# TensorE issue order in the three graph-convolution layers, with filler matmuls at the start of the later layers

A Trainium2 kernel in raw Bass, reviewed for correctness before it was run.

## The reference

~~~python
import numpy as np
import jax
import jax.numpy as jnp
def _softmax(x, axis=-1):
    return jax.nn.softmax(x, axis=axis)
def _gelu(x):
    return jax.nn.gelu(x, approximate=True)
def _silu(x):
    return jax.nn.silu(x)
def _sigmoid(x):
    return jax.nn.sigmoid(x)
def _layernorm(x, axis=-1, eps=1e-05):
    m = jnp.mean(x, axis=axis, keepdims=True)
    v = jnp.var(x, axis=axis, keepdims=True)
    return (x - m) / jnp.sqrt(v + eps)
def _scatter_add(tgt, idx, src, axis=0):
    return tgt.at[idx].add(src)
def _segment_sum(src, seg, n):
    return jax.ops.segment_sum(src, seg, n)
kernel_name = 'mk_gnn_resnorm_d2_gnn_r64_092025'
def setup_inputs(seed: int=0):
    np.random.seed(seed)
    _w = jnp.asarray
    def _rec_inputs():
        import jax
        import jax.numpy as jnp
        _gk = jax.random.key(seed)
        x = -0.0003713 + 1 * jax.random.normal(jax.random.fold_in(_gk, 1), (50000, 256), jnp.float32)
        src = jax.random.randint(jax.random.fold_in(_gk, 2), (12500,), 0, 50000, jnp.int32)
        dst = jnp.minimum((50000 * jax.random.uniform(jax.random.fold_in(_gk, 3), (12500,)) ** 2.0).astype(jnp.int32), 49999)
        _o = jnp.argsort(dst, stable=True)
        src = src[_o]
        dst = dst[_o]
        return (x, src, dst)
    x, src, dst = _rec_inputs()
    def _L0_gnn_setup():
        import jax, jax.numpy as jnp
        import numpy as np
        N_NODES = 50000
        N_EDGES = 25000
        H_SIZE = 256
        HEADS = 8
        HEAD_DIM = H_SIZE // HEADS
        NEG_SLOPE = 0.2
        key = jax.random.key(seed)
        k_x, k_e, k_w, k_as, k_ad, k_b = jax.random.split(key, 6)
        x = jax.random.normal(k_x, (N_NODES, H_SIZE), dtype=jnp.float32)
        edge_index = jax.random.randint(k_e, (2, N_EDGES), 0, N_NODES, dtype=jnp.int64)
        scale = 1.0 / np.sqrt(H_SIZE)
        W = jax.random.normal(k_w, (H_SIZE, HEADS, HEAD_DIM), dtype=jnp.float32) * scale
        att_src = jax.random.normal(k_as, (HEADS, HEAD_DIM), dtype=jnp.float32) * scale
        att_dst = jax.random.normal(k_ad, (HEADS, HEAD_DIM), dtype=jnp.float32) * scale
        bias = jnp.zeros((H_SIZE,), dtype=jnp.float32)
        return {'x': x, 'edge_index': edge_index, 'W': W, 'att_src': att_src, 'att_dst': att_dst, 'bias': bias}
    _L0_gnn_all = _L0_gnn_setup()
    _L0_gnn_in = {k: v for k, v in _L0_gnn_all.items() if k in ('W', 'att_src', 'att_dst', 'bias')}
    del _L0_gnn_all
    def _L1_gnn_setup():
        import jax, jax.numpy as jnp
        import numpy as np
        N_NODES = 20000
        N_EDGES = 5000
        D = 256
        N_LAYERS = 3
        BN_EPS = 1e-05
        key = jax.random.key(seed)
        ks = jax.random.split(key, 5)
        x = jax.random.normal(ks[0], (N_NODES, D), dtype=jnp.float32)
        src = jax.random.randint(ks[1], (N_EDGES,), 0, N_NODES)
        dst = jax.random.randint(ks[2], (N_EDGES,), 0, N_NODES)
        scale = 1.0 / np.sqrt(D)
        thetas = jax.random.normal(ks[3], (N_LAYERS, D, D), dtype=jnp.float32) * scale
        phis = jax.random.normal(ks[4], (N_LAYERS, D, D), dtype=jnp.float32) * scale
        gammas = jnp.ones((N_LAYERS, D), dtype=jnp.float32)
        betas = jnp.zeros((N_LAYERS, D), dtype=jnp.float32)
        return {'x': x, 'src': src, 'dst': dst, 'thetas': thetas, 'phis': phis, 'gammas': gammas, 'betas': betas}
    _L1_gnn_all = _L1_gnn_setup()
    _L1_gnn_in = {k: v for k, v in _L1_gnn_all.items() if k in ('thetas', 'phis', 'gammas', 'betas')}
    del _L1_gnn_all
    return {'x': x, 'src': src, 'dst': dst, 'L0_gnn_W': _L0_gnn_in['W'], 'L0_gnn_att_src': _L0_gnn_in['att_src'], 'L0_gnn_att_dst': _L0_gnn_in['att_dst'], 'L0_gnn_bias': _L0_gnn_in['bias'], 'L1_gnn_thetas': _L1_gnn_in['thetas'], 'L1_gnn_phis': _L1_gnn_in['phis'], 'L1_gnn_gammas': _L1_gnn_in['gammas'], 'L1_gnn_betas': _L1_gnn_in['betas']}
def reference(x, src, dst, L0_gnn_W, L0_gnn_att_src, L0_gnn_att_dst, L0_gnn_bias, L1_gnn_thetas, L1_gnn_phis, L1_gnn_gammas, L1_gnn_betas):
    import jax
    import jax.numpy as jnp
    def _L0_gnn_ref(x, edge_index, W, att_src, att_dst, bias):
        import jax, jax.numpy as jnp
        import numpy as np
        N_NODES = 50000
        N_EDGES = 25000
        H_SIZE = 256
        HEADS = 8
        HEAD_DIM = H_SIZE // HEADS
        NEG_SLOPE = 0.2
        N = x.shape[0]
        h = jnp.einsum('nf,fhd->nhd', x, W)
        a_src = jnp.sum(h * att_src, axis=-1)
        a_dst = jnp.sum(h * att_dst, axis=-1)
        src = edge_index[0]
        dst = edge_index[1]
        e = jax.nn.leaky_relu(a_src[src] + a_dst[dst], NEG_SLOPE)
        e_max = jax.ops.segment_max(e, dst, num_segments=N)
        e_exp = jnp.exp(e - e_max[dst])
        denom = jax.ops.segment_sum(e_exp, dst, num_segments=N)
        alpha = e_exp / (denom[dst] + 1e-16)
        msg = h[src] * alpha[:, :, None]
        out = jax.ops.segment_sum(msg, dst, num_segments=N)
        out = out.reshape(N, -1) + bias
        return jax.nn.relu(out)
    def _L1_gnn_ref(x, src, dst, thetas, phis, gammas, betas):
        import jax, jax.numpy as jnp
        import numpy as np
        N_NODES = 20000
        N_EDGES = 5000
        D = 256
        N_LAYERS = 3
        BN_EPS = 1e-05
        N = x.shape[0]
        for l in range(thetas.shape[0]):
            xi = x[src]
            xj = x[dst]
            e = jax.nn.relu((xj - xi) @ thetas[l].T + xi @ phis[l].T)
            agg = jax.ops.segment_max(e, src, num_segments=N)
            agg = jnp.where(agg < -1e+30, 0.0, agg)
            mu = agg.mean(axis=0)
            var = agg.var(axis=0)
            x = jax.nn.relu((agg - mu) * jax.lax.rsqrt(var + BN_EPS) * gammas[l] + betas[l])
        return x
    edge_index = jnp.stack([src, dst])
    x = _layernorm(x + _L0_gnn_ref(x, edge_index, L0_gnn_W, L0_gnn_att_src, L0_gnn_att_dst, L0_gnn_bias), axis=-1)
    x = _layernorm(x + _L1_gnn_ref(x, src, dst, L1_gnn_thetas, L1_gnn_phis, L1_gnn_gammas, L1_gnn_betas), axis=-1)
    return x
_drawn_inputs = setup_inputs
def setup_inputs(seed=0):
    import zlib
    import numpy as np
    out = dict(_drawn_inputs(seed))
    spreads = {'L0_gnn_bias': (0.0, 0.1), 'L1_gnn_gammas': (1.0, 0.2), 'L1_gnn_betas': (0.0, 0.1)}
    factors = {'L0_gnn_att_src': 2.667, 'L0_gnn_att_dst': 6.821}
    for name, (base, spread) in spreads.items():
        noise = np.random.default_rng([zlib.crc32(name.encode()), seed]).standard_normal(out[name].shape)
        drawn = base * np.exp(spread * noise) if base else spread * noise
        out[name] = jnp.asarray(drawn.astype(out[name].dtype))
    for name, factor in factors.items():
        out[name] = (out[name] * factor).astype(out[name].dtype)
    return out
~~~

## The kernel before

This version passed the check below.

Parts that the change does not touch are left out, as marked.

~~~python
from contextlib import ExitStack
import struct
import concourse.bass as bass
from concourse import mybir
from concourse.alu_op_type import AluOpType as ALU
ACT = mybir.ActivationFunctionType
AX = mybir.AxisListType
F32 = mybir.dt.float32
I32 = mybir.dt.int32
P = 128
N = 50000
E = 12500
D = 256
H = 8
HD = D // H
L = 3
G = 4
SUP = G * P
NS = -(-E // SUP)
EP = NS * SUP
NC = EP // P
EPS = 1e-5
SLOPE = 0.2
BIG = 1e30
SKIP = 65536
ZERO_SLOT = EP - 1
assert E < EP and EP < P * P and N < SKIP
MID = 25000
UP = 24872
DOWN = 57895
PAD_ID = 57384
PAD_KEY = struct.unpack("<f", struct.pack("<I", ((PAD_ID - UP) << 16) | PAD_ID))[0]
IDP = 125
IDC = E // IDP
assert IDP * IDC == E and MID - UP >= 128 and DOWN - N < SKIP // 2 + DOWN
NB = P // H
BQ = EP // NB
assert NB * BQ == EP
PR = 10
PG = N // (P * PR)
PTAIL = N - PG * P * PR
PRE_RING = 4
PRE_SORT = 4
PRE_BIG = 8
assert 0 < PTAIL <= P
DENSE_RING = 7
ROOT = 16
assert ROOT * ROOT == D
def gnn(nc, x, src, dst, w, att_src, att_dst, bias, theta_t, phi_t, gammas, betas, out):
    ctx = ExitStack()
    with ctx:
        def sem(name):
            return ctx.enter_context(nc.semaphore(name))
        def sb(name, shape, dt=F32):
            return ctx.enter_context(nc.sbuf_tensor(name, shape, dt))
        same_dram = nc.dram_tensor("same", (EP,), F32).ap()
        next_dram = nc.dram_tensor("next_same", (EP,), F32).ap()
        neg_dram = nc.dram_tensor("not_same", (EP,), F32).ap()
        end_dram = nc.dram_tensor("last_of", (EP,), F32).ap()
        slot_dram = nc.dram_tensor("slot_of", (P * (-(-N // P)), 1), I32).ap()
        score_dram = nc.dram_tensor("scores", (H, EP), F32).ap()
        alpha_dram = nc.dram_tensor("alphas", (H, EP), F32).ap()
        xd_dram = nc.dram_tensor("x_dst", (EP, D), F32).ap()
        x1_dram = nc.dram_tensor("x1", (N, D), F32).ap()
        x1s_dram = nc.dram_tensor("x1_src", (EP, D), F32).ap()
        agg_dram = [nc.dram_tensor(f"agg{l}", (EP, D), F32).ap() for l in range(L - 1)]
        big = sb("big", [P, NS * 2 * SUP])
        ARENA = 21504
        arena = sb("arena", [P, ARENA])
        def part_of(lo, n, rows=P):
            assert lo + n <= ARENA
            return arena[0:rows, lo:lo + n]
# ... lines 73 to 87 left out
        D_DST, S_SRC, D_SRC, S_DST, D_END, S_END = range(6)
        ps = ctx.enter_context(nc.psum_tensor("ps", [P, 8, 512], F32))
# ... lines 90 to 224 left out
        LISTS = 18432
# ... lines 226 to 253 left out
        MR = 3
# ... lines 255 to 267 left out
        RC = 3
# ... lines 269 to 273 left out
        sq = part_of(15360, 512)
        thp = part_of(18432, 3072).rearrange("p (l a k f) -> p l a k f", l=L, a=2, k=2)
        mask = part_of(15872, 1024).rearrange("p (b q) -> p b q", b=2)
        mask_n = part_of(16896, 1024).rearrange("p (b q) -> p b q", b=2)
# ... lines 278 to 283 left out
        FX = 4
        FT = 4
# ... lines 286 to 299 left out
        tiles_needed = sb("tiles_needed", [1, PG + 1], I32)
        def in_steps(stages, count):
            for s in range(count + max(lag for lag, _ in stages)):
                for lag, f in stages:
                    if 0 <= s - lag < count:
                        f(s - lag)
        def in_big(g):
            return PRE_SORT <= g < PRE_SORT + PRE_BIG
        def ring_use(g):
            return g if g < PRE_SORT else g - PRE_BIG
        def group_at(use):
            return use if use < PRE_SORT else use + PRE_BIG
        RING_USES = PG + 1 - PRE_BIG
        def pre_rows(g):
            if in_big(g):
                lo = NS * 2 * SUP - (PRE_SORT + PRE_BIG - g) * PR * D
                return big[:, lo:lo + PR * D].rearrange("p (r f) -> p r f", r=PR)
            return pre[:, ring_use(g) % PRE_RING, :, :]
        def loaded(e, g):
            if in_big(g):
                e.wait_ge(s_big_x[(g - PRE_SORT) * 2 // PRE_BIG], 16)
            else:
                e.wait_ge(s_rows_in[ring_use(g) % PRE_RING], 16 * (ring_use(g) // PRE_RING + 1))
        def all_stored(e):
# ... lines 324 to 327 left out
        def node_rows(g):
            if g == PG:
                return slice(PG * P * PR, N), PTAIL, 1
            return slice(g * P * PR, (g + 1) * P * PR), P, PR
        def setup_pool(pl):
            pl.memset(sort_buf[0], PAD_KEY).then_inc(s_key_pad, 1)
            pl.memset(ident[:, :], 0.0).then_inc(s_const, 1)
            pl.memset(signs[:, :, :], 1.0).then_inc(s_const, 1)
            pl.wait_ge(s_const, 2)
            pl.affine_select(out=ident[:, :], in_=ident[:, :], compare_op=ALU.not_equal, fill=1.0, base=0,
                             pattern=[[-1, P]], channel_multiplier=1).then_inc(s_const, 1)
            def flip(k, period, lo, hi):
# ... lines 340 to 364 left out
        CONST = 18
        SIGNS = 9
# ... lines 367 to 379 left out
        PARAMS = 6 * 16
# ... lines 381 to 400 left out
        ROW_PIECES = {0: (1, 0, 4), 1: (1, 4, 7), 2: (1, 7, 10), 4: (2, 0, 4), 5: (2, 4, 7), 6: (2, 7, 10), 8: (3, 0, 4), 9: (3, 4, 7), 10: (3, 7, 10)}
        turned_keys = [bank[5][:, 0:2 * P], bank[6][:, 0:2 * P]]
        def sort_dve(v):
# ... lines 404 to 449 left out
            for k in range(1, 7):
                for bit in range(k - 1, -1, -1):
                    exchange(sort_buf[cur], bit)
                flip_free(2 + k if k < 6 else 8)
                if k == 5:
                    rows_add(v, 0, 0, PR)
# ... lines 456 to 462 left out
            for k in range(8, 15):
# ... lines 464 to 474 left out
                for bit in range(5, -1, -1):
                    exchange(sort_buf[cur], bit)
            return cur
        def sort_sizes():
            n, cur, marks = 1, 0, []
# ... lines 480 to 484 left out
            for k in range(8, 15):
# ... lines 486 to 491 left out
                cur = (cur + 7) % 2
            return marks, cur
        SORT_MARKS, SORTED = sort_sizes()
        def sort_pe(pe):
            pe.wait_ge(s_const, 3)
            pe.wait_ge(s_signs, SIGNS)
            for c, k in enumerate((0, 2, 3, 4, 5, 6, 7, 8)):
                pe.transpose(bank[7][:, c:c + 1], signs[0:1, k, :], ident[0:1, 0:1]).then_inc(s_sign_col, 1)
            for i, (n, cur) in enumerate(SORT_MARKS):
                pe.wait_ge(s_sort, n)
                for k in range(2):
                    pe.transpose(turned_keys[i % 2][:, k * P:(k + 1) * P], sort_buf[cur][:, k * P:(k + 1) * P], ident[:, :]).then_inc(s_sort_turned, 1)
        def lists_dve(v):
            keys = sort_buf[SORTED].bitcast(I32)
# ... lines 506 to 532 left out
        def lists_pe(pe):
            pe.wait_ge(s_const, CONST)
            pe.wait_ge(s_decoded, 8)
            pe.matmul(bank[7][:, 8:10], shift_down[:, :], ext[:, :, P], start=True, stop=True).then_inc(s_edge_cols, 1)
            pe.matmul(bank[7][:, 10:12], shift_up[:, :], ext[:, :, 1], start=True, stop=True).then_inc(s_edge_cols, 1)
            for k in range(2):
                pe.transpose(bank[0][:, k * P:(k + 1) * P], ext[:, k, 1:P + 1], ident[:, :]).then_inc(s_lists_turned, 1)
            for k in range(2):
                pe.transpose(bank[0][:, (2 + k) * P:(3 + k) * P], low_f[:, k, :], ident[:, :]).then_inc(s_lists_turned, 1)
            pe.wait_ge(s_lists, 1)
            for k in range(2):
                pe.transpose(bank[1][:, k * P:(k + 1) * P], end_id[:, k, :], ident[:, :]).then_inc(s_lists_turned, 1)
        def lists_sync(sp):
            def put(flat, tile):
# ... lines 547 to 574 left out
        def first_pe(pe):
            pe.wait_ge(s_const, 3)
            pe.wait_ge(s_decoded, 8)
            pe.transpose(bank[4][0:1, 0:P], ext[:, 1, 1:2], ident[:, :]).then_inc(s_first_turned, 1)
        def first_dve(v):
            n = 0
# ... lines 581 to 592 left out
        SLOTS_EARLY = 11
        SLOTS_STEPS = 7
# ... lines 595 to 597 left out
        def slots_pool(pl):
            pl.wait_ge(s_idx, 3)
            pl.wait_ge(s_slot_init, 16)
            for c in range(NC):
                pl.indirect_dma_start(slot_dram[:, :], bass.IndirectOffsetOnAxis(ap=idx[:, S_END, c:c + 1], axis=0),
                                      slot_of_pos[:, c:c + 1], None, bounds_check=N - 1, oob_is_err=False).then_inc(s_slot_put, 16)
                if c == 3 * NC // 4:
                    pl.wait_ge(s_h_done, 2 * NS)
# ... lines 606 to 609 left out
        def pre_load(a, use):
            g = group_at(use)
            rows, p, r = node_rows(g)
            b, u = use % PRE_RING, use // PRE_RING
            if u:
                a.wait_ge(s_rows_stored[b], 16 * u)
            a.dma_start(pre[0:p, b, 0:r, :], x[rows, :].rearrange("(p r) f -> p r f", r=r)).then_inc(s_rows_in[b], 16)
        def big_load_sync(sp):
            n = PRE_BIG // 2
# ... lines 619 to 623 left out
        def pre_store(a, g):
            rows, p, r = node_rows(g)
            stored = s_big_stored[g - PRE_SORT] if in_big(g) else s_rows_stored[ring_use(g) % PRE_RING]
            a.wait_ge(s_pre_normed, g + 1)
            a.dma_start(x1_dram[rows, :].rearrange("(p r) f -> p r f", r=r), pre_rows(g)[0:p, 0:r, :]).then_inc(stored, 16)
        def row_bias_dve(v):
            v.wait_ge(s_bias, 16)
# ... lines 631 to 668 left out
        def newtons(g):
            return 5 * g if g <= PRE_SORT else 5 * PRE_SORT + 4 * (g - PRE_SORT)
        def rbias_dve(v):
            v.wait_ge(s_bias, 16)
# ... lines 673 to 676 left out
        def pre_stats(v, g):
            rows, p, r = node_rows(g)
            e, c = g % 2, g - PRE_SORT
            y = pre_rows(g)[0:p, 0:r, :]
# ... lines 681 to 692 left out
        def pre_std(a, g):
            rows, p, r = node_rows(g)
            e = g % 2
            a.wait_ge(s_pre_mv, g - PRE_SORT + 1)
            a.wait_ge(s_pre_newton, newtons(g - 1))
            a.activation(std[0:p, e, 0:r], mv[0:p, e, 0:r, 1], ACT.Sqrt, bias=eps_b[0:p, :]).then_inc(s_pre_std, 1)
        def pre_finish(v, g):
            rows, p, r = node_rows(g)
            b, e = g % PRE_RING, g % 2
            near, off, d = recip_ps[0:p, 0:r], offset_ps[0:p, 0:r], step[0:p, 0:r]
            v.wait_ge(s_pre_std, g + 1)
            if g >= PRE_RING:
                v.wait_ge(s_pre_normed, g - PRE_RING + 1)
            v.reciprocal(near, std[0:p, e, 0:r]).then_inc(s_pre_newton, 1)
            v.wait_ge(s_pre_newton, newtons(g) + 1)
            v.scalar_tensor_tensor(d, mv[0:p, e, 0:r, 1], EPS, near, ALU.add, ALU.mult).then_inc(s_pre_newton, 1)
            v.scalar_tensor_tensor(off, mv[0:p, e, 0:r, 0], -1.0, near, ALU.mult, ALU.mult).then_inc(s_pre_newton, 1)
            v.wait_ge(s_pre_newton, newtons(g) + 2)
            v.scalar_tensor_tensor(d, d, -0.5, near, ALU.mult, ALU.mult).then_inc(s_pre_newton, 1)
            v.wait_ge(s_pre_newton, newtons(g) + 4)
            v.scalar_tensor_tensor(inv[0:p, b, 0:r], d, 1.5, near, ALU.add, ALU.mult).then_inc(s_pre_shift, 1)
            v.scalar_tensor_tensor(shift[0:p, b, 0:r], d, 1.5, off, ALU.add, ALU.mult).then_inc(s_pre_shift, 1)
        def pre_norm(a, g):
            rows, p, r = node_rows(g)
            b = g % PRE_RING
            a.wait_ge(s_pre_shift, 2 * g + 2)
# ... lines 719 to 734 left out
        def gat_pe(pe):
            pe.wait_ge(s_weights, 8)
            pe.wait_ge(s_idx, 3)
            def turn(t):
                for n in range(4):
                    a, j = 1 - n // 2, n % 2
# ... lines 741 to 744 left out
                    for g in range(G):
                        m = pe.transpose(bank[n][:, g * P:(g + 1) * P], rows_in[:, t % 2, a, g, j * P:(j + 1) * P], ident[:, :])
                    m.then_inc(s_row_turned, 1)
            def products(t):
                par = t % 2
                pe.wait_ge(s_row_kept, 4 * t + 4)
                if t:
                    pe.wait_ge(s_score, t)
                else:
                    pe.wait_ge(s_first, 2)
                for n in range(4):
# ... lines 756 to 758 left out
                for j in range(2):
# ... lines 760 to 763 left out
                    m.then_inc(s_h_done, 1)
            in_steps([(0, turn), (1, products)], NS)
        def gat_keep(a, t):
            par = t % 2
# ... lines 768 to 804 left out
        def soft_flags_pe(pe):
            pe.wait_ge(s_score, NS)
            pe.wait_ge(s_soft_flags, 5)
            for k in range(4):
                pe.transpose(bank[4][0:1, k * P:(k + 1) * P], soft_col[:, k:k + 1], ident[:, :]).then_inc(s_soft_rows, 1)
        def soft_rows_dve(v):
            v.wait_ge(s_soft_rows, 4)
# ... lines 812 to 822 left out
        def soft_carry_pe(pe, at, rows_before, cols_before):
            pe.wait_ge(s_soft, at + 2)
            pe.transpose(bank[4][0:1, 0:P], fw[:, BQ - 1:BQ], ident[:, :]).then_inc(s_soft_rows, 1)
            pe.transpose(bank[4][0:1, P:2 * P], bw[:, 0:1], ident[:, :]).then_inc(s_soft_rows, 1)
            pe.wait_ge(s_soft, at + 4)
            pe.transpose(bank[4][:, 256:257], carry_row[:, 0, 0:P], ident[0:1, 0:1]).then_inc(s_soft_cols, 1)
            pe.transpose(bank[4][:, 257:258], carry_row[:, 1, 1:P + 1], ident[0:1, 0:1]).then_inc(s_soft_cols, 1)
        def soft_carry_dve(v, at, rows_before, cols_before, fold, merge, gate):
            v.wait_ge(s_soft_rows, rows_before + 2)
# ... lines 832 to 891 left out
        MSG_IN = 2 * 16
        def msg_dve(v):
            v.wait_ge(s_h_kept, 2 * NS)
            def sums(t):
# ... lines 896 to 902 left out
                if t:
                    v.wait_ge(s_num, 2 * t)
                else:
                    v.wait_ge(s_rows_stored[0], 16 * len(range(0, RING_USES, PRE_RING)))
                for j in range(2):
                    v.tensor_tensor_scan(num[:, par, j, :], same_b[:, b, :], al_ps[par][:, j, :],
                                         num[:, 1 - par, j, SUP - 1:SUP] if t else 0.0, ALU.mult, ALU.add).then_inc(s_num, 1)
            def rows(t):
                q = t % 4
                v.wait_ge(s_num_turned, t + 1)
# ... lines 913 to 919 left out
            def finish(t):
                if t % 2 == 0 and t < NS - 1:
                    return
                k, n = t // 2, 1 + t % 2
                part_k = slice(2 * (k % 2), 2 * (k % 2) + n)
                near, off, d = recip1_ps[:, 0:n, :], offset1_ps[:, 0:n, :], step1[:, 0:n, :]
                v.wait_ge(s_x1_std, k + 1)
                if k > 1:
                    v.wait_ge(s_x1_normed, 2 * (k - 1))
                if k:
                    v.wait_ge(s_x1_shift, 2 * k)
                v.reciprocal(near, std1[:, part_k, :]).then_inc(s_x1_newton, 1)
                v.wait_ge(s_x1_newton, 4 * k + 1)
                v.scalar_tensor_tensor(d, var1[:, part_k, :], EPS, near, ALU.add, ALU.mult).then_inc(s_x1_newton, 1)
                v.scalar_tensor_tensor(off, mean1[:, part_k, :], float(ROOT), near, ALU.mult, ALU.mult).then_inc(s_x1_newton, 1)
                v.wait_ge(s_x1_newton, 4 * k + 2)
                v.scalar_tensor_tensor(d, d, -0.5, near, ALU.mult, ALU.mult).then_inc(s_x1_newton, 1)
                v.wait_ge(s_x1_newton, 4 * k + 4)
                v.scalar_tensor_tensor(inv1[:, part_k, :], d, 1.5, near, ALU.add, ALU.mult).then_inc(s_x1_shift, 1)
                v.scalar_tensor_tensor(shift1[:, part_k, :], d, 1.5, off, ALU.add, ALU.mult).then_inc(s_x1_shift, 1)
            in_steps([(0, sums), (2, finish), (1, rows)], NS)
        def msg_pe(pe):
            pe.wait_ge(s_h_kept, 2 * NS)
            pe.wait_ge(s_const, CONST)
            def alphas(t):
# ... lines 945 to 949 left out
                for j in range(2):
                    pe.matmul(al_ps[t % 2][:, j, :], head_of[:, j, :], al[:, t % MR, :], start=True, stop=True).then_inc(s_al, 1)
            def turn(t):
                par = t % 2
                pe.wait_ge(s_num, 2 * t + 2)
                if t:
                    pe.wait_ge(s_x1_sum, G * t)
                for g in range(G):
                    for j in range(2):
                        m = pe.transpose(bank[g // 2][:, (g % 2) * D + j * P:(g % 2) * D + (j + 1) * P],
                                         num[:, par, j, g * P:(g + 1) * P], ident[:, :])
                m.then_inc(s_num_turned, 1)
            in_steps([(0, alphas), (1, turn)], NS)
        def msg_act(a):
            def stds(t):
# ... lines 965 to 971 left out
                a.wait_ge(s_x1_squares, G * (t + 1))
                if t % 2 or t == NS - 1:
                    part_k = slice(2 * (k % 2), 2 * (k % 2) + 1 + t % 2)
                    a.activation(std1[:, part_k, :], var1[:, part_k, :], ACT.Sqrt, bias=eps_b[:, :]).then_inc(s_x1_std, 1)
# ... lines 976 to 982 left out
            for t in range(NS):
                stds(t)
                if t % 2:
                    normed(t - 1)
                if t % 2 or t == NS - 1:
                    normed(t)
        def x1_pool(pl):
            all_stored(pl)
            for t in range(NS):
                pl.wait_ge(s_x1_normed, t + 1)
                for g in range(G):
                    pl.indirect_dma_start(x1_dram[:, :], bass.IndirectOffsetOnAxis(ap=idx[:, D_END, t * G + g:t * G + g + 1], axis=0),
                                          x1_big[:, t, g, :], None, bounds_check=N - 1, oob_is_err=False).then_inc(s_x1_put, 16)
            pl.wait_ge(s_x1_put, 16 * NC)
        def theta_sync(sp):
            for l in range(L):
                sp.dma_start(thp[:, l, 0, :, :], theta_t[l].rearrange("(k p) n -> p k n", p=P)).then_inc(s_theta, 16)
                sp.dma_start(thp[:, l, 1, :, :], phi_t[l].rearrange("(k p) n -> p k n", p=P)).then_inc(s_theta, 16)
        def theta_dve(v):
            v.wait_ge(s_theta, 2 * L * 16)
            for l in range(L):
                v.tensor_tensor(thp[:, l, 1, :, :], thp[:, l, 1, :, :], thp[:, l, 0, :, :], ALU.subtract).then_inc(s_phi, 1)
        turn_bank = [bank[0], bank[1]]
        far_bank = [bank[2], bank[3]]
        near_bank = [bank[4], bank[5]]
        row_bank = [bank[6], bank[7]]
        def half(j, t):
            return h_big[:, t, j, :]
        def turns_before(l, t):
            return 4 * t if l == 0 else 4 * NS + 2 * NS * (l - 1) + 2 * t
        def tiles_before(par, l, t):
            return l * (NS // 2 + 1 - par) + t // 2
        def ring_before(b, l, t):
            return l * len(range(b, NS, RC)) + t // RC
        def conv_sync(sp, l):
            def masks(t):
# ... lines 1019 to 1025 left out
            def store(t):
                sp.wait_ge(s_agg_kept, 2 * (l * NS + t) + 2)
                sp.dma_start(agg_dram[l][t * SUP:(t + 1) * SUP, :].rearrange("(g p) f -> p g f", p=P), agg_rows[:, t % 2, :, :]).then_inc(s_agg_stored[t % 2], 16)
            first = 2 if l else 0
            for s in range(first, NS + 3):
                if l < L - 1 and 0 <= s - 3:
                    store(s - 3)
                if s < (NS + 2 if l < L - 1 else NS):
                    masks(s)
            if l < L - 1:
                for par in range(2):
                    sp.wait_ge(s_agg_stored[par], 16 * tiles_before(par, l + 1, 0))
                sp.sem_inc(s_agg_ready, 1)
            if l == 0:
                for b in range(RC):
                    sp.wait_ge(s_x1s_stored[b], 16 * len(range(b, NS, RC)))
                sp.sem_inc(s_x1s_ready, 1)
        def first_pool(pl):
            for t in range(NS):
                b = t % RC
                if t >= RC:
                    pl.wait_ge(s_x1s_stored[b], 16 * (t // RC))
                    pl.wait_ge(s_conv_turned, turns_before(0, t - RC + 1))
                for a, k, got in ((1, S_DST, s_far_got), (0, S_SRC, s_near_got)):
                    for g in range(G):
                        pl.indirect_dma_start(conv_in[:, b, a, g, :], None, x1_dram[:, :],
                                              bass.IndirectOffsetOnAxis(ap=idx[:, k, t * G + g:t * G + g + 1], axis=0)).then_inc(got[b], 16)
        def later_pool(pl, l):
            pl.wait_ge(s_agg_ready, l)
            if l == 1:
                pl.wait_ge(s_x1s_ready, 1)
                pl.wait_ge(s_slot_got, 16 * G * SLOTS_EARLY)
            for t in range(NS):
                b = t % RC
                if l == 1:
                    for k in range(2):
                        if t == SLOTS_EARLY + k * SLOTS_STEPS:
                            pl.wait_ge(s_slot_late[k], 16 * G * SLOTS_STEPS)
                    for c in range(3 * t + min(t, 2), min(3 * t + min(t, 1) + 4, G * (NS - SLOTS_EARLY))):
                        slot_lookup(pl, SLOTS_EARLY * G + c, s_slot_late[c // (G * SLOTS_STEPS)])
                pl.wait_ge(s_conv_turned, turns_before(l, max(t - RC + 1, 0)))
                for g in range(G):
                    pl.indirect_dma_start(conv_in[:, b, 1, g, :], None, agg_dram[l - 1][:, :],
                                          bass.IndirectOffsetOnAxis(ap=slot[:, t * G + g:t * G + g + 1], axis=0)).then_inc(s_far_got[b], 16)
        def conv_pe(pe, l):
            if l == 0:
                pe.wait_ge(s_phi, L)
                pe.wait_ge(s_x1_sum, G * NS)
            def turn(t):
                b = t % RC
                pe.wait_ge(s_far_got[b], 64 * (ring_before(b, l, t) + 1))
                for n in range(4 if l == 0 else 2):
                    a, j = 1 - n // 2, n % 2
                    if n == 2:
                        pe.wait_ge(s_near_got[b], 64 * (t // RC + 1))
                    use = turns_before(l, t) + n
                    if use > 1:
                        pe.wait_ge(s_conv_kept, use - 1)
                    for g in range(G):
                        m = pe.transpose(turn_bank[j][:, g * P:(g + 1) * P], conv_in[:, b, a, g, j * P:(j + 1) * P], ident[:, :])
                    m.then_inc(s_conv_turned, 1)
            def far(t):
                tl, par = l * NS + t, t % 2
                for j in range(2):
                    pe.wait_ge(s_conv_kept, turns_before(l, t) + 2)
                    if tl:
                        pe.wait_ge(s_conv_scan, 2 * tl - 1 + j)
                    for k in range(2):
                        m = pe.matmul(far_bank[j], thp[:, l, 0, k, j * P:(j + 1) * P], far_t[:, par, k, :], start=(k == 0), stop=(k == 1))
                    m.then_inc(s_far_done, 1)
            def near(t):
                tl, par = l * NS + t, t % 2
                for j in range(2):
                    if l == 0:
                        pe.wait_ge(s_conv_kept, turns_before(l, t) + 4)
                    else:
                        pe.wait_ge(s_near_kept, 2 * (tl - NS) + 2)
                    if tl:
                        pe.wait_ge(s_conv_ends, 2 * tl - 1 + j)
                    for k in range(2):
                        m = pe.matmul(near_bank[j], thp[:, l, 1, k, j * P:(j + 1) * P], near_t[:, par, k, :], start=(k == 0), stop=(k == 1))
                    m.then_inc(s_near_done, 1)
            def products(t):
                far(t)
                if l == 0 or t:
                    near(t)
            def rows(t):
                tl = l * NS + t
                pe.wait_ge(s_conv_ends, 2 * tl + 2)
                for b in range(2):
                    if tl:
                        pe.wait_ge(s_agg_kept, 2 * tl - 1 + b)
                    for g in range(2 * b, 2 * b + 2):
                        for k in range(2):
                            m = pe.transpose(row_bank[b][:, (g % 2) * D + k * P:(g % 2) * D + (k + 1) * P], half(k, t)[:, g * P:(g + 1) * P], ident[:, :])
                    m.then_inc(s_agg_turned, 1)
            if l:
                near(0)
            in_steps([(0, turn), (1, products)] + ([(2, rows)] if l < L - 1 else []), NS)
        def conv_act(a, l):
            if l:
                a.wait_ge(s_bn_ready, l)
            def keep(t):
                tl, par = l * NS + t, t % 2
                if t > 1:
                    a.wait_ge(s_far_done, 2 * tl - 2)
                    a.wait_ge(s_near_done, 2 * tl - 2)
                if l == 0:
                    for n in range(4):
                        a.wait_ge(s_conv_turned, 4 * t + n + 1)
                        kept = (far_t, near_t)[n // 2]
                        a.activation(kept[:, par, n % 2, :], turn_bank[n % 2], ACT.Copy).then_inc(s_conv_kept, 1)
                        if n == 2:
                            b = t % RC
                            a.wait_ge(s_near_got[b], 64 * (t // RC + 1))
                            a.dma_start(x1s_dram[t * SUP:(t + 1) * SUP, :].rearrange("(g p) f -> p g f", p=P), conv_in[:, b, 0, :, :]).then_inc(s_x1s_stored[b], 16)
                else:
                    for j in range(2):
                        a.activation(near_t[:, par, j, :], half(j, t), ACT.Relu, scale=bn_scale[:, j:j + 1], bias=bn_shift[:, j:j + 1]).then_inc(s_near_kept, 1)
                    for j in range(2):
                        a.wait_ge(s_conv_turned, turns_before(l, t) + j + 1)
                        a.activation(far_t[:, par, j, :], turn_bank[j], ACT.Relu, scale=bn_scale[:, j:j + 1], bias=bn_shift[:, j:j + 1]).then_inc(s_conv_kept, 1)
            def squares(t):
                tl = l * NS + t
                for j in range(2):
                    a.wait_ge(s_conv_ends, 2 * tl + j + 1)
                    if tl or j:
                        a.wait_ge(s_conv_squared, 2 * tl + j)
                    a.activation(sq, half(j, t), ACT.Square, accum_out=part[:, 1, j, t:t + 1]).then_inc(s_conv_squared, 1)
            def keep_rows(t):
                tl, par = l * NS + t, t % 2
                if tl > 1:
                    a.wait_ge(s_agg_stored[par], 16 * tiles_before(par, l, t))
                for b in range(2):
                    a.wait_ge(s_agg_turned, 2 * tl + b + 1)
                    a.activation(agg_rows[:, par, 2 * b:2 * b + 2, :].rearrange("p g f -> p (g f)"), row_bank[b], ACT.Copy).then_inc(s_agg_kept, 1)
            in_steps([(0, keep)] + ([(3, keep_rows)] if l < L - 1 else []) + [(2, squares)], NS)
        def conv_dve(v, l):
            for t in range(NS):
                tl, par = l * NS + t, t % 2
                v.wait_ge(s_conv_mask[tl % 2], 32 * (tl // 2 + 1))
                for j in range(2):
                    v.wait_ge(s_far_done, 2 * tl + j + 1)
                    initial = runmax[:, 1 - par, j, SUP - 1:SUP] if t else 0.0
                    v.tensor_tensor_scan(runmax[:, par, j, :], mask[:, tl % 2, :], far_bank[j], initial, ALU.add, ALU.max).then_inc(s_conv_scan, 1)
                for j in range(2):
                    v.wait_ge(s_conv_scan, 2 * tl + j + 1)
                    v.wait_ge(s_near_done, 2 * tl + j + 1)
                    v.tensor_tensor(near_bank[j], runmax[:, par, j, :], near_bank[j], ALU.add).then_inc(s_conv_summed, 1)
# ... lines 1175 to 1179 left out
        BN_STEPS = 12
# ... lines 1181 to 1223 left out
        def last_state_pe(pe):
            for j in range(2):
                pe.wait_ge(s_c_steps, 2 + j)
                pe.matmul(bank[6][:, j * P:(j + 1) * P], cmat[:, :], ident[:, :], start=True, stop=True).then_inc(s_c_turned, 1)
        def final_sync(sp):
            sp.wait_ge(s_conv_squared, 2 * NS * L)
# ... lines 1230 to 1240 left out
        def final_pe(pe):
            def mean(t):
# ... lines 1243 to 1248 left out
                m.then_inc(s_fin_mean, 1)
            def turn(t):
                par = t % 2
                pe.wait_ge(s_state_c, 2 * t + 2)
                if t > 1:
                    pe.wait_ge(s_fin_sum, t - 1)
                for g in range(G):
                    for k in range(2):
                        m = pe.transpose(bank[2 * par + g // 2][:, (g % 2) * D + k * P:(g % 2) * D + (k + 1) * P],
                                         fin_t[:, t % FT, k, g * P:(g + 1) * P], ident[:, :])
                m.then_inc(s_fin_turned, 1)
            in_steps([(0, mean), (2, turn)], NS)
        def final_dve(v):
            def less_means(t):
# ... lines 1263 to 1267 left out
            def sums(t):
# ... lines 1269 to 1271 left out
                v.tensor_tensor(x1_big[:, t, :, :], ps[:, 2 * par:2 * par + 2, :].rearrange("p b (s f) -> p (b s) f", f=D), fin_x[:, t % FX, :, :],
                                ALU.add).then_inc(s_fin_sum, 1)
            in_steps([(0, less_means), (3, sums)], NS)
        def final_pool(pl):
            pl.sem_inc(s_fin_progress, 1)
            def put(t):
                pl.wait_ge(s_fin_sum, t + 1)
                for g in range(G):
                    pl.indirect_dma_start(x1_dram[:, :], bass.IndirectOffsetOnAxis(ap=idx[:, S_END, t * G + g:t * G + g + 1], axis=0),
                                          x1_big[:, t, g, :], None, bounds_check=N - 1, oob_is_err=False).then_inc(s_fin_put[t % 2], 16)
            def landed(t):
                pl.wait_ge(s_fin_put[t % 2], 64 * (t // 2 + 1))
                pl.sem_inc(s_fin_progress, 1)
            in_steps([(0, put), (1, landed)], NS)
        def ring_uses(b, count=PG + 1):
            return (len(range(b, RING_USES, PRE_RING)) if b < PRE_RING else 0) + len(range(b, count, DENSE_RING))
        def dense_sync(sp):
            def load(g):
                rows, p, r = node_rows(g)
                b = g % DENSE_RING
                if g >= DENSE_RING:
# ... lines 1293 to 1295 left out
                sp.wait_ge(s_fin_progress, sp.value_load(tiles_needed[0:1, g:g + 1], min_val=1, max_val=NS + 1))
                sp.dma_start(y_tile[0:p, b, 0:r, :], x1_dram[rows, :].rearrange("(p r) f -> p r f", r=r)).then_inc(s_rows_in[b], 16)
            def store(g):
                rows, p, r = node_rows(g)
                b = g % DENSE_RING
                sp.wait_ge(s_dense_normed, g + 1)
                sp.dma_start(out[rows, :].rearrange("(p r) f -> p r f", r=r), y_tile[0:p, b, 0:r, :]).then_inc(s_rows_stored[b], 16)
            in_steps([(DENSE_RING - 1, store), (0, load)], PG + 1)
            for b in range(DENSE_RING):
                sp.wait_ge(s_rows_stored[b], 16 * ring_uses(b))
        def dense_dve(v):
            def add(g):
                rows, p, r = node_rows(g)
                b = g % DENSE_RING
                y = y_tile[0:p, b, 0:r, :]
                v.wait_ge(s_rows_in[b], 16 * ring_uses(b, g + 1))
                v.tensor_tensor(y, y, c_ps[0:p, :].unsqueeze(1).to_broadcast([p, r, D]), ALU.add).then_inc(s_dense_y, 1)
            def normed(g):
                rows, p, r = node_rows(g)
                b = g % DENSE_RING
                i, d, var, y = inv[0:p, g % 2, 0:r], step[0:p, 0:r], msq[0:p, b, 0:r], y_tile[0:p, b, 0:r, :]
# ... lines 1317 to 1325 left out
                v.tensor_tensor(y, y, inv_ps[0:p, g % 2, 0:r].unsqueeze(2).to_broadcast([p, r, D]), ALU.mult).then_inc(s_dense_normed, 1)
            in_steps([(0, add), (2, normed)], PG + 1)
        def dense_act(a):
            for g in range(PG + 1):
                rows, p, r = node_rows(g)
                b = g % DENSE_RING
                a.wait_ge(s_dense_y, g + 1)
# ... lines 1333 to 1343 left out
        EARLY = PRE_SORT + NS
        @block.sync
        def _(sp):
# ... lines 1347 to 1357 left out
            theta_sync(sp)
            in_steps([(0, lambda t: msg_load(sp, t))], NS)
            for l in range(L):
                conv_sync(sp, l)
# ... lines 1362 to 1470 left out
def layout(x, src, dst, L0_gnn_W, L0_gnn_att_src, L0_gnn_att_dst, L0_gnn_bias,
# ... lines 1472 to 1474 left out
    turned = lambda a: np.ascontiguousarray(np.asarray(a).transpose(0, 2, 1))
    return {
        "x": np.ascontiguousarray(x), "src": np.ascontiguousarray(src), "dst": np.ascontiguousarray(dst),
        "w": np.ascontiguousarray(L0_gnn_W).reshape(D, D), "att_src": np.ascontiguousarray(L0_gnn_att_src).reshape(D),
# ... lines 1479 to 1482 left out
def kernel(x, src, dst, L0_gnn_W, L0_gnn_att_src, L0_gnn_att_dst, L0_gnn_bias,
# ... lines 1484 to 1486 left out
    from concourse.bass_utils import run_bass_kernel_spmd
    nc = bacc.Bacc("TRN2", target_bir_lowering=False, num_devices=1)
    arrays = layout(x, src, dst, L0_gnn_W, L0_gnn_att_src, L0_gnn_att_dst, L0_gnn_bias,
                    L1_gnn_thetas, L1_gnn_phis, L1_gnn_gammas, L1_gnn_betas)
    args = [nc.dram_tensor(name, a.shape, mybir.dt.from_np(a.dtype), kind="ExternalInput").ap() for name, a in arrays.items()]
    out = nc.dram_tensor("out", (N, D), F32, kind="ExternalOutput").ap()
    gnn(nc, *args, out)
    run = run_bass_kernel_spmd(nc, [arrays], core_ids=[0])
    return run.results[0]["out"]
~~~

## The change

The change reorders the TensorE stream of the graph-convolution layers so that each product is issued closer to the data it needs. In layer 0 the far and near transposes of a tile are split, the previous tile's near product runs between them, and the tile's own far product follows in the same trip. In layers 1 and 2 the first two tiles are issued without the one-step lag. Identity matmuls into an idle PSUM bank occupy the array around the batch-norm gap so that its clock does not fall back.

~~~diff
--- before.py
+++ after.py
@@ -1070,15 +1070,16 @@
         def conv_pe(pe, l):
             if l == 0:
                 pe.wait_ge(s_phi, L)
                 pe.wait_ge(s_x1_sum, G * NS)
-            def turn(t):
+            def turn(t, near_rows):
                 b = t % RC
-                pe.wait_ge(s_far_got[b], 64 * (ring_before(b, l, t) + 1))
-                for n in range(4 if l == 0 else 2):
+                if near_rows:
+                    pe.wait_ge(s_near_got[b], 64 * (t // RC + 1))
+                else:
+                    pe.wait_ge(s_far_got[b], 64 * (ring_before(b, l, t) + 1))
+                for n in (2, 3) if near_rows else (0, 1):
                     a, j = 1 - n // 2, n % 2
-                    if n == 2:
-                        pe.wait_ge(s_near_got[b], 64 * (t // RC + 1))
                     use = turns_before(l, t) + n
                     if use > 1:
                         pe.wait_ge(s_conv_kept, use - 1)
                     for g in range(G):
@@ -1104,12 +1105,12 @@
                         pe.wait_ge(s_conv_ends, 2 * tl - 1 + j)
                     for k in range(2):
                         m = pe.matmul(near_bank[j], thp[:, l, 1, k, j * P:(j + 1) * P], near_t[:, par, k, :], start=(k == 0), stop=(k == 1))
                     m.then_inc(s_near_done, 1)
-            def products(t):
-                far(t)
-                if l == 0 or t:
-                    near(t)
+            def keep_clock(count):
+                pe.wait_ge(s_conv_scan, 2 * NS * l)
+                for _ in range(count):
+                    pe.matmul(far_bank[0], ident[:, :], thp[:, l, 0, :, :].rearrange("p k f -> p (k f)"), start=True, stop=True)
             def rows(t):
                 tl = l * NS + t
                 pe.wait_ge(s_conv_ends, 2 * tl + 2)
                 for b in range(2):
@@ -1118,11 +1119,37 @@
                     for g in range(2 * b, 2 * b + 2):
                         for k in range(2):
                             m = pe.transpose(row_bank[b][:, (g % 2) * D + k * P:(g % 2) * D + (k + 1) * P], half(k, t)[:, g * P:(g + 1) * P], ident[:, :])
                     m.then_inc(s_agg_turned, 1)
-            if l:
-                near(0)
-            in_steps([(0, turn), (1, products)] + ([(2, rows)] if l < L - 1 else []), NS)
+            if l == 0:
+                for t in range(NS):
+                    turn(t, False)
+                    if t > 0:
+                        near(t - 1)
+                    turn(t, True)
+                    if t > 1:
+                        rows(t - 2)
+                    far(t)
+                near(NS - 1)
+                rows(NS - 2)
+                rows(NS - 1)
+                return
+            keep_clock(4)
+            near(0)
+            keep_clock(5)
+            turn(0, False)
+            far(0)
+            turn(1, False)
+            far(1)
+            near(1)
+            for s in range(2, NS + 2):
+                if s < NS:
+                    turn(s, False)
+                if 2 < s <= NS:
+                    far(s - 1)
+                    near(s - 1)
+                if l < L - 1:
+                    rows(s - 2)
         def conv_act(a, l):
             if l:
                 a.wait_ge(s_bn_ready, l)
             def keep(t):
~~~

## The check

The check is the build for the chip, then a run in the instruction-level simulator with its race detector on. The run must end, and the outputs must be finite and agree with the reference within bounds. The ways it can end:

A. it passes
B. a data race: two accesses to the same memory (SBUF, PSUM or DRAM) that nothing orders, a PSUM bank conflict among them
C. a semaphore race: a wait that different increments can meet, or an increment or clear that is not ordered with a wait and can change what the wait sees
D. deadlock or hang: instructions wait on each other for ever, whether the build finds the cycle, the simulator stops, or the run times out
E. NaN or inf turns up in an output or on the way
F. wrong values: finite, but they differ from the reference by more than the check allows
G. a read of memory that was never written or still holds another tile's data, or an access out of bounds
H. the build refuses the kernel: no space, an operand or instruction that the hardware rules do not allow, or a check of the builder such as low-precision accumulation
I. the chip stops the program with an error

## The review, before the run

Sizes: `NS` = 25, `RC` = 3, so `s_conv_scan` and `s_conv_ends` each gain 50 per layer.

**Coverage and counter order.** In layer 0, turns still issue as n = 0, 1, 2, 3 for each tile, so `turns_before(0, t) = 4 * t` keeps its meaning for ACT and for Pool's ring wait. Near runs for 0..23 inside the loop and 24 after it. Rows runs for 0..22 inside, then 23 and 24. Far runs for 0..24. In later layers, far and near 0 and 1 are peeled. The guard `2 < s <= NS` gives 2..24 once each, and rows(0..24) comes from s = 2..26, only for layer 1. No tile is doubled or missed.

**Layer 0 liveness, trip t.**
- `turn(t, False)` needs `s_conv_kept` up to 4t, which is keep(t-1).
- `near(t-1)` needs the same count, plus `s_conv_ends` of tile t-2. That tile's far and near products are already issued.
- `turn(t, True)` needs 4t+1 and 4t+2, the first two copies of keep(t). ACT reaches them after keep_rows(t-4) and squares(t-3). keep(t) itself asks `s_near_done` ≥ 2t-2, which is near(t-2), issued in trip t-1.
- `rows(t-2)` needs `s_agg_kept` from keep_rows(t-3). ACT runs that after keep(t), whose four turns precede `rows` in PE order.
- `far(t)` needs 4t+2 and the scan of tile t-1. Its mask follows store(t-4) on sync, which is already reachable.
- The tail has the same shape. No cycle.

**Later layers.** `far(1)` now precedes `turn(2)`. It needs keep(1), which for t = 1 has no far/near wait, and the scan of tile 0, whose mask was prefetched by the preceding layer. `near(1)` needs the ends of tile 0, and near(0) is issued first. keep(2) asks `s_far_done` only through tile 0. masks(3) waits on store(0), hence on rows(0) at s = 2 and turn(3) at s = 3. PE first needs tile 3's scan at far(4), s = 5. No cycle.

**Buffers.**
- `turn_bank[j]`: guarded by `use - 1`, which covers the previous use two turns back.
- `far_t`, `near_t`: keep(t+2) waits for 2t+2 completed products. Across layers, `s_bn_ready` orders ACT after the preceding layer's products.
- `far_bank`, `near_bank`, `row_bank`: the scan, ends and agg_kept waits are untouched.
- `conv_in`: the near half still waits on `s_near_got[b]`, now at the head of its half-turn. Pool's reuse wait still covers all four turns.
- `half(j, t)`: read by rows after `s_conv_ends`, as before.

**Filler matmuls.** The operands are `ident` and `thp[:, l, 0, :, :]`, both initialised and ordered by the constant waits and `s_phi`. Output is 128 × 512 fp32, exactly one bank. Each has `start=True, stop=True`, so nothing accumulates, and far(0) also starts fresh. `pe.wait_ge(s_conv_scan, 2 * NS * l)` puts them after the last DVE read of `far_bank[0]`, at 50 or 100. DVE reads that bank again only after `s_far_done`, which the fillers do not increment. Repeated PE writes to the bank have no semaphore, but the Trainium skill's PSUM page says matmuls start and complete in program order. The existing k = 0, 1 pairs already rely on that.

**Numerics.** Every product keeps its operands and k order. Results should be unchanged.

**Least trusted place.** `keep_clock` writes bank 2 while DVE and ACT run the omitted batch-norm code. If that code kept scratch in bank 2, the scan wait would not cover it. The skill's PSUM page makes any two engines on one bank and quadrant a collision. The visible batch-norm results `bn_scale` and `bn_shift` are per-partition operands. The visible conv code uses bank 2 only for far products, so this looks unlikely.

A 0.88, B 0.05, C 0.01, D 0.03, E 0.005, F 0.01, G 0.005, H 0.01, I 0.00

Forecast: A

## The result

The version passed the check. It also gave the right result on a Trainium2 chip.

## An earlier try

An earlier version of this change deadlocked:

~~~text
DeadlockException: Deadlock detected!
simulate(): machine quiescent with 22 timeline(s) still parked — deadlock:
  core 0 I-10744: parked on SemWait { wait: SyncWait { sync_type: semaphore, id: 205, ant_name: Some("conv_mask_1"), wait_mode: sem_ge_imm, wait_value: Some(64), wait_reg: None }, receive_overhead_ns: 11 }
  core 0 I-14041: parked on DeviceAcquire { device: Engine { engine: PE, component: WAIT_STAGE }, role: OTHER, parts: DeviceParts { mask: 65535, mode: 0 } }
  core 0 I-14041: parked on SemWait { wait: SyncWait { sync_type: semaphore, id: 226, ant_name: Some("agg_kept"), wait_mode: sem_ge_imm, wait_value: Some(1), wait_reg: None }, receive_overhead_ns: 29 }
  core 0 I-14042: parked on DeviceAcquire { device: Engine { engine: PE, component: WAIT_STAGE }, role: OTHER, parts: DeviceParts { mask: 65535, mode: 0 } }
  core 0 I-14043: parked on DeviceAcquire { device: Engine { engine: PE, component: WAIT_STAGE }, role: OTHER, parts: DeviceParts { mask: 65535, mode: 0 } }
  core 0 I-14044: parked on DeviceAcquire { device: Engine { engine: PE, component: WAIT_STAGE }, role: OTHER, parts: DeviceParts { mask: 65535, mode: 0 } }
[cut]
~~~

From that version to this one:

~~~diff
--- before.py
+++ after.py
@@ -1119,21 +1119,21 @@
                     for g in range(2 * b, 2 * b + 2):
                         for k in range(2):
                             m = pe.transpose(row_bank[b][:, (g % 2) * D + k * P:(g % 2) * D + (k + 1) * P], half(k, t)[:, g * P:(g + 1) * P], ident[:, :])
                     m.then_inc(s_agg_turned, 1)
             if l == 0:
                 for t in range(NS):
                     turn(t, False)
                     if t > 0:
                         near(t - 1)
+                    turn(t, True)
                     if t > 1:
                         rows(t - 2)
-                    turn(t, True)
                     far(t)
                 near(NS - 1)
                 rows(NS - 2)
                 rows(NS - 1)
                 return
             keep_clock(4)
             near(0)
             keep_clock(5)
             turn(0, False)
~~~

## Why

The evidence settles one place: where `turn(t, True)` stands against `rows(t - 2)` in layer 0. The earlier try issued `rows(t - 2)` first and deadlocked. This version swaps the two and passes. The diff between them shows no other change.

**The cycle in the earlier try.** The tool shows a wait on `agg_kept` for value 1, with PE's wait stage held. In `rows`, `pe.wait_ge(s_agg_kept, 2 * tl - 1 + b)` gives 1 only for tl = 1, b = 0. That is `rows(1)`, issued in trip t = 3.

- PE order in trip 3 was `turn(3, False)`, `near(2)`, `rows(1)`, `turn(3, True)`, `far(3)`.
- ACT runs `in_steps([(0, keep)] + ([(3, keep_rows)] ...) + [(2, squares)], NS)`, so its step 3 is `keep(3)`, then `keep_rows(0)`, then `squares(1)`.
- `keep(3)` waits `a.wait_ge(s_conv_turned, 4 * t + n + 1)`. For n = 2 that is 15.
- `turn(3, False)` brings the count to 14. The fifteenth comes from `turn(3, True)`, which stood behind `rows(1)` on PE.
- The first `s_agg_kept` increment comes from `keep_rows(0)`, which stands behind `keep(3)` on ACT.

So PE at `rows(1)` waits for ACT, and ACT inside `keep(3)` waits for PE. The parked `conv_mask_1` wait for 64 is a consequence. `32 * (tl // 2 + 1)` is 64 on the odd semaphore at tile 3. On sync, `masks(3)` follows `store(0)`, which wants `s_agg_kept` at 2.

`rows(0)` in trip 2 escaped because of `if tl:`. Trip 3 is the first that can stick.

**Why this version holds.** In trip t, `rows(t - 2)` asks for 2t-5 and 2t-4, both from `keep_rows(t - 3)`. ACT does that right after `keep(t)`, which needs turn counts up to 4t+4. All four turns of tile t now precede `rows` on PE. Besides `s_near_got`, `turn(t, True)` itself asks for `s_conv_kept` 4t+1 and 4t+2. Those are the copies with n = 0 and 1, fed by `turn(t, False)`.

Layer 1 obeys the same rule: `turn(s, False)` comes before `rows(s - 2)` in each trip that has a turn. By the same counts, issuing `rows(s - 2)` first there would close a like cycle from `rows(1)` on (not run).

**Filler matmuls.** They write `far_bank[0]`, which DVE reads in its scan. `pe.wait_ge(s_conv_scan, 2 * NS * l)` puts them after 50 or 100 scans. DVE's next scan of that bank waits on `s_far_done`, which the fillers do not raise. `far(0)` starts again with `start=(k == 0)`, so filler values do not reach a product.

The wait may be partly redundant. The preceding layer's `rows(24)` already waited for `s_conv_ends` at 50 or 100, although the lines that raise that semaphore are left out. No run without the scan wait is shown.

**What is not settled.** The pass with the race detector on shows no fault reported on bank 2, though the batch-norm lines are left out. Nothing shown says whether the fillers keep the clock up or the new order is faster.

## On a chip

This version also gave the right result on a Trainium2 chip, so little about correctness stays open beyond what that result exercised. Whether four and five filler matmuls keep the array at its full clock is open: the Trainium skill's page "TensorE: Matmul & The Clock Gate" ties the clock to activity over a window of about 3.4 µs, and no timing is shown.

## The review in hindsight

The forecast was right. The deciding step is the one on `rows(t-2)`: "ACT runs that after keep(t), whose four turns precede `rows` in PE order." It names the ordering whose reversal deadlocked the earlier try, and it holds: the counts 2t-5 and 2t-4 come from `keep_rows(t-3)`. The companion step, that `turn(t, True)` needs 4t+1 and 4t+2, the first two copies of keep(t), rules out the opposite cycle.

The weakness is in emphasis. The review gave its least-trust place to bank 2 under `keep_clock`, resting on lines that are left out. The tightest constraint lay in the visible layer 0 loop. The review states that order as a fact and does not say that moving `turn(t, True)` below `rows(t - 2)` would stop the kernel at `rows(1)`.

## What to carry to other kernels

When a unit of work on one engine is split and other work is put between the halves, find the engine that consumes both halves as one block, and list what stands behind that block in its queue. If the inserted work waits on something behind it, and that queue's order is kept, the second half must be issued first. Check the first trip in which every guarded wait is active: here `if tl:` let `rows(0)` through, and `rows(1)` was the one that stuck. In a deadlock dump, solve the printed wait value for tile and half, then treat the other parked waits as possible consequences until the cycle is closed.
